# A change to a kernel

A Trainium2 kernel in raw Bass. Each change is traced through the code before it is run; then its result is given, and at the end why.

## The inputs

From the reference program:

~~~python
kernel_name = 'mk_prb_d1_jaxref_r4_4ffff2'
~~~

The reference program's inputs, by name, type and shape:

~~~text
L0_attn_x: float32 [16, 512, 256]
L0_attn_log_lambda: float32 [64]
L0_attn_B_w: float32 [64, 256]
L0_attn_C_w: float32 [256, 64]
L0_attn_D_skip: float32 [256]
L0_attn_ssm_norm_w: float32 [256]
L0_attn_ffn_norm_w: float32 [256]
L0_attn_w1: float32 [688, 256]
L0_attn_w2: float32 [256, 688]
L0_attn_w3: float32 [688, 256]
L0_ffn_gate_w: float32 [32, 256]
L0_ffn_gate_bias: float32 [32]
L0_ffn_w_gate: float32 [32, 128, 256]
L0_ffn_w_up: float32 [32, 128, 256]
L0_ffn_w_down: float32 [32, 256, 128]
L0_ffn_sh_gate: float32 [256, 256]
L0_ffn_sh_up: float32 [256, 256]
L0_ffn_sh_down: float32 [256, 256]
~~~

## The kernel

This version passes the check below. Parts that the changes do not touch are left out, as marked.

~~~python
from contextlib import ExitStack
import concourse.bass as bass
from concourse import mybir
P = 128
F32 = mybir.dt.float32
BF16 = mybir.dt.bfloat16
U32 = mybir.dt.uint32
ALU = mybir.AluOpType
ACT = mybir.ActivationFunctionType
AX_X = mybir.AxisListType.X
ds = bass.ds
D = 256
DC = D // P
N_STATE = 64
D_FF = 688
FT = -(-D_FF // P)
E = 32
# ... lines 18 to 28 left out
GT = 4
G = GT * P
class Steps:
    def __init__(self, eng, sem):
        self.eng, self.sem, self.n = eng, sem, 0
# ... lines 34 to 38 left out
def build(nc, x, log_lambda, BT, CT, D_skip, ssm_w, ssm_w_col, ffn_w_col, w13T, w2T, gateT, gate_bias, wexp,
          shguT, shdT, out):
    T = x.shape[0]
    NT = T // P
    GROUPS = T // G
    HALVES = 2
    HT = NT // HALVES
    HW = HT * E
    NTILE = HT * K + E
    PAIRS = NTILE // 2
    ALL = HALVES * PAIRS
# ... lines 50 to 55 left out
    FIRST = 9
    LATE = range(FIRST, GROUPS)
    QUARTER = HT // 4
    assert GROUPS == 16 and NT == 64 and CH == 8 and NTILE % 2 == 0
# ... lines 60 to 65 stand in the diff
            return ctx.enter_context(nc.sbuf_tensor(name, shape, dt))
        def sem(name):
            return ctx.enter_context(nc.semaphore(name))
        def sems(name, n):
            return [sem(f"{name}{j}") for j in range(n)]
        big = sb("big", [P, E * WEXP])
        AT_X = 11264
        AT_ROWS = AT_X + 4 * GT * D
        assert AT_ROWS + HT * ROW == E * WEXP
        xr = [big[:, AT_X + j * GT * D:AT_X + (j + 1) * GT * D].rearrange("p (t d) -> p t d", d=D) for j in range(4)]
        xe = sb("xe", [P, HT * ROW])
        rows_of = [big[:, AT_ROWS:].rearrange("p (t w) -> p t w", w=ROW), xe[:, :].rearrange("p (t w) -> p t w", w=ROW)]
        gathered_at = [xe[:, j * K * D:(j + 1) * K * D].rearrange("p (k d) -> p k d", d=D) for j in range(RING)]
        part_tile = [xe[:, (RING * K + j) * D:(RING * K + j + 1) * D] for j in range(RING)]
        w13 = sb("w13", [P, 2, DC, D_FF])
# ... lines 81 to 89 stand in the diff
        bias_row = sb("bias_row", [P, E])
        loglam = sb("loglam", [N_STATE, 1])
        lam = sb("lam", [N_STATE, 1])
        lam_b = sb("lam_b", [N_STATE, G])
        ident = sb("ident", [P, P])
        before = sb("before", [P, P], BF16)
        ones_bf = sb("ones_bf", [P, P], BF16)
        zeros_bf = sb("zeros_bf", [P, P], BF16)
        ln_eps = sb("ln_eps", [P, 1])
        rms_eps = sb("rms_eps", [P, 1])
        slots = sb("slots", [P, NT, K], U32)
        te_row = sb("te_row", [1, 2 * HALVES * NTILE], U32)
        te_u = sb("te_u", [P, 2, TE_C], U32)
        bn6 = sb("bn6", [P, 2, GT, 6])
        mv = sb("mv", [P, NT, 2])
        rstd = sb("rstd", [P, NT])
        nmr = sb("nmr", [P, NT])
        rinv = sb("rinv", [P, NT])
        ssz = sb("ssz", [P, GT])
        rz = sb("rz", [P, GT])
# ... lines 110 to 114 left out
        logits = scratch(NT * E)
        scores = scratch(NT * E)
        sc, work, sel, table, wt = (scratch(HW) for _ in range(5))
# ... lines 118 to 121 left out
        top_slots = scratch(HT * K)
        ne, ntf, endt, base, nt_f, ones_e, full_f, full, unused_f, unused_i = (scratch(E) for _ in range(10))
        nt_u, full_u, unused_u = nt_f.bitcast(U32), full_f.bitcast(U32), unused_i.bitcast(U32)
        in_part = nt_f
        den = scratch(HT)
# ... lines 127 to 131 left out
        pad_starts = [scratch(E).bitcast(U32) for _ in range(HALVES)]
        ssmw_row = wt[:, 0:D]
        hi01, lo01, hi23, lo23 = (work[:, k * HT * NG:(k + 1) * HT * NG] for k in range(4))
        gs, rank, beats = (sel[:, k * HT * NG:(k + 1) * HT * NG] for k in range(3))
        gs_tg, rank_tg, beats_tg = (a.rearrange("p (t g) -> p t g", g=NG) for a in (gs, rank, beats))
        def te(a):
# ... lines 138 to 144 stand in the diff
            at[0] += n
# ... lines 146 to 152 stand in the diff
        at_zT = at[0]
        zT = take(DC * G).rearrange("p (c n) -> p c n", c=DC)
        HR = 3
        h = [take(G) for _ in range(HR)]
        gate = [take(G) for _ in range(2)]
        part_early = [take(GT * D).rearrange("p (t d) -> p t d", d=D) for _ in range(2)]
# ... lines 159 to 165 stand in the diff
        eg = [take(2 * P).rearrange("p (s n) -> p s n", n=P) for _ in range(2)]
        assert at[0] <= at_zT
        at[0] = at_zT
        ey = [take(2 * D).rearrange("p (s d) -> p s d", d=D) for _ in range(RING)]
        wgu = [take(4 * INNER * 2).rearrange("p (s w) -> p s w", s=2) for _ in range(2)]
        eh = [take(2 * P).rearrange("p (s n) -> p s n", n=P) for _ in range(2)]
        xn_late = big[:, 0:GT * D].rearrange("p (t d) -> p t d", d=D)
        part_late = [big[:, (1 + j) * GT * D:(2 + j) * GT * D].rearrange("p (t d) -> p t d", d=D) for j in range(3)]
        ps = ctx.enter_context(nc.psum_tensor("ps", [P, 8, 512], F32))
        x_loaded = sems("x_loaded", 4)
        router_loaded = sem("router_loaded")
# ... lines 177 to 185 left out
        a0_xn_dve = sem("a0_xn_dve")
        a0_xn_act = sem("a0_xn_act")
# ... lines 188 to 194 stand in the diff
        scores_ready = sem("scores_ready")
        rms_x_ready = sem("rms_x_ready")
        bT_folded = sem("bT_folded")
# ... lines 198 to 203 left out
        padded = sems("padded", HALVES)
# ... lines 205 to 207 left out
        te_stored = sems("te_stored", HALVES)
        te_loaded = sem("te_loaded")
# ... lines 210 to 218 stand in the diff
        x_used = sem("x_used")
        rms_z_ready = sem("rms_z_ready")
# ... lines 221 to 223 left out
        gu_ready = sem("gu_ready")
        gate_ready = sem("gate_ready")
# ... lines 226 to 228 left out
        part_stored = sems("part_stored", 2)
        scattered = [sems(f"scattered{h_}_", 4) for h_ in range(HALVES)]
        wexp_loaded = sem("wexp_loaded")
        rows_loaded = sems("rows_loaded", RING)
# ... lines 233 to 239 left out
        ey_act = sem("ey_act")
        ey_dve = sem("ey_dve")
        ey_stored = sems("ey_stored", RING)
        gathered = sems("gathered", RING)
        part_loaded = sems("part_loaded", RING)
# ... lines 245 to 251 stand in the diff
        def group_rows(t, g):
            return t[g * G:(g + 1) * G, :].rearrange("(t p) d -> p t d", p=P)
# ... lines 254 to 264 left out
        def combine_after(n):
            return [i for i in range(HT) if PAIRS + 6 + i * 13 // 3 == n]
# ... lines 267 to 273 left out
        def _(sp):
            def load_x(n, g):
                sp.dma_start(xr[n % 4], group_rows(x, g)).then_inc(x_loaded[n % 4], 16)
            def load_x_a0(n):
                if n >= 4:
# ... lines 279 to 288 stand in the diff
                             (cT[:, :], CT), (ffnw_col[:, :], ffn_w_col),
                             (shgu[:, :, :, :], shguT), (w13[:, :, :, :], w13T),
                             (w2[:, 0:FT - 1, :], w2T[0:(FT - 1) * P, :].rearrange("(f p) d -> p f d", p=P)),
                             (w2[0:D_FF - (FT - 1) * P, FT - 1, :], w2T[(FT - 1) * P:, :]),
                             (shd[:, :, :], shdT)):
# ... lines 294 to 299 stand in the diff
                             .rearrange("(t p) w -> p t w", p=P),
                             pad_row.unsqueeze(1).to_broadcast([P, E, ROW])).then_inc(padded[half], 16)
# ... lines 302 to 307 left out
            def turn_tile_experts(half):
# ... lines 309 to 312 left out
                for k in range(2):
                    at_row = (k * HALVES + half) * NTILE
                    sp.dma_start(te_row[:, at_row:at_row + NTILE], te_dram[half, k:k + 1, 0:NTILE]
                                 ).then_inc(te_loaded, 16)
            def load_wexp(lo, hi):
                sp.dma_start(big[:, lo:hi], wexp[:, lo:hi]).then_inc(wexp_loaded, 16)
# ... lines 319 to 330 stand in the diff
                    store_padding(1, range(E))
                if g == 4:
# ... lines 333 to 339 left out
            sp.wait_ge(x_used, FIRST)
            load_wexp(AT_X, AT_ROWS)
            sp.wait_ge(xposed, FIRST)
# ... lines 343 to 345 left out
            store_part(FIRST - 1)
# ... lines 347 to 355 left out
            sp.wait_ge(zposed, FIRST)
            sp.wait_ge(gu_ready, CH * (FIRST - 1) + 2)
            sp.wait_ge(rms_z_ready, FIRST)
            for n in range(RING):
                load_rows(n)
            for par in range(2):
                sp.wait_ge(part_stored[par], 16 * len(range(par, FIRST, 2)))
            for n in range(ALL):
                sp.wait_ge(ey_act, n + 1)
                sp.wait_ge(ey_dve, n + 1)
# ... lines 366 to 368 left out
                if n + RING < ALL:
# ... lines 370 to 374 left out
            assert not combine_after(ALL - 2) and not combine_after(ALL - 1)
            sp.wait_ge(wgu_ready, ALL)
            for g in range(FIRST, FIRST + 4):
# ... lines 378 to 384 stand in the diff
                        sp.wait_ge(x_used, g + 1)
                        load_x(g + 4, g + 4)
            for t in range(GT):
                store_out((GROUPS - 1) * GT + t)
            for q in range(RING):
                sp.wait_ge(out_stored[q], 16 * (NT // RING))
        @block.gpsimd
        def _(pool):
            step = Steps(pool, pool_step)
            step.done(nc.gpsimd.memset(ident[:, :], 0.0))
# ... lines 395 to 398 left out
            nc.gpsimd.memset(rms_eps[:, :], RMS_EPS)
            step.wait()
            nc.gpsimd.affine_select(out=ident[:, :], in_=ident[:, :], compare_op=ALU.not_equal, fill=1.0, base=0,
# ... lines 402 to 409 left out
            nc.gpsimd.memset(restart_et.rearrange("p (e t) -> p e t", t=HT)[:, :, 0:1], 0.0
# ... lines 411 to 418 left out
            for half in range(HALVES):
# ... lines 420 to 422 left out
                for t in range(HT):
                    for k in range(K):
                        pool.indirect_dma_start(
                            out=sorted_rows[half],
                            out_offset=bass.IndirectOffsetOnAxis(ap=slots[:, half * HT + t, k:k + 1], axis=0),
                            in_=rows_of[half][:, t, :], in_offset=None).then_inc(scattered[half][t // QUARTER], 16)
            scattered_all(pool, 1)
            for half in range(HALVES):
                results_stored(pool, PAIRS * (half + 1))
                for i in range(half * HT, (half + 1) * HT):
# ... lines 433 to 437 left out
                            in_offset=bass.IndirectOffsetOnAxis(ap=slots[:, i, k:k + 1], axis=0)
                        ).then_inc(gathered[i % RING], 16)
# ... lines 440 to 446 stand in the diff
                nc.scalar.activation(rstd[:, g * GT:(g + 1) * GT], mv[:, g * GT:(g + 1) * GT, 1], ACT.Sqrt,
                                     bias=ln_eps[:, :]).then_inc(std_ready, 1)
            def a0_normalise(g):
                act.wait_ge(nmr_ready, g + 1)
                for t in range(GT // 2, GT):
                    i = g * GT + t
                    last = nc.scalar.activation(xn_a0(g)[:, t, :], xr[g % 4][:, t, :],
                                                ACT.Identity, bias=nmr[:, i:i + 1], scale=rstd[:, i:i + 1])
# ... lines 455 to 457 left out
            def a0_copy(g):
                act.wait_ge(a0_xposed, g + 1)
                for c in range(DC):
                    last = nc.scalar.activation(a0_xT[g % 2][:, c, :], ps[:, 2 * (g % 2) + c, :], ACT.Copy)
# ... lines 462 to 468 stand in the diff
                                     ).then_inc(logits_kept, 1)
            for g in range(-3, GROUPS):
                if 0 <= g + 2 < GROUPS:
                    a0_normalise(g + 2)
                if 0 <= g + 1 < GROUPS:
                    a0_copy(g + 1)
                if 0 <= g + 3 < GROUPS:
                    a0_std(g + 3)
                if g >= 0:
# ... lines 478 to 485 stand in the diff
                for c in range(DC):
                    last = nc.scalar.activation(xT[:, c, :], ps[:, c, :], ACT.Copy)
                last.then_inc(xT_ready, 1)
            def rms_z(n):
# ... lines 490 to 494 left out
                nc.scalar.activation(ssz[:, :], ssz[:, :], ACT.Sqrt, bias=rms_eps[:, :], scale=1.0 / D
                                     ).then_inc(rms_z_ready, 1)
            def zT_copy(n):
                act.wait_ge(zposed, n + 1)
                for c in range(DC):
                    last = nc.scalar.activation(zT[:, c, :], ps[:, c, :], ACT.Copy)
                last.then_inc(zT_ready, 1)
            def gate_tile(g, s):
# ... lines 503 to 507 left out
                nc.scalar.activation(gate[s % 2][0:m, :], ps[0:m, 2 + 2 * (s % 2), :], ACT.Silu
                                     ).then_inc(gate_ready, 1)
            def act_group(g, more):
                for s in range(CH):
                    gate_tile(g, s)
                    if more and s == 1:
                        xT_copy(g + 1)
                    if more and s == 5:
                        rms_z(g + 1)
                if more:
                    zT_copy(g + 1)
            xT_copy(0)
            act.wait_ge(consts_loaded, 16 * CONSTS)
            nc.scalar.activation(lam[:, :], loglam[:, :], ACT.Sigmoid).then_inc(lam_ready, 1)
# ... lines 522 to 527 stand in the diff
            regs = [[act.alloc_register(f"act_expert{j}_{k}") for k in range(4)] for j in range(3)]
            def load_experts(n):
                act.load(regs[n // 2 % 3], te_row[0:1, HALVES * NTILE + 2 * n:HALVES * NTILE + 2 * n + 4])
            def rT_copy(n):
                act.wait_ge(rposed, n + 1)
                nc.scalar.activation(rT[n % 2], ps[:, n % 2, :], ACT.Copy).then_inc(rT_ready, 1)
            def e_gate(n):
                act.wait_ge(egu_ready, n + 1)
                nc.scalar.activation(
                    eg[n % 2], ps[:, 2 + n % 2, :].rearrange("p (s u i) -> p s u i", s=2, u=2)[:, :, 0, :], ACT.Silu
                ).then_inc(eg_ready, 1)
            def e_out(n):
# ... lines 540 to 543 left out
                nc.scalar.activation(ey[n % RING][:, 0, :], ps[:, 4 + 2 * (n % 2), 0:D], ACT.Copy,
                                     scale=rows[n % RING][:, 0, ds(e + D, 1)]).then_inc(ey_act, 1)
            act.wait_ge(te_loaded, 16 * 2 * HALVES)
            for par in range(2):
                act.wait_ge(part_stored[par], 16 * len(range(par, FIRST, 2)))
            rT_copy(0)
            for n in range(ALL):
# ... lines 551 to 553 left out
                if n + 1 < ALL:
# ... lines 555 to 557 left out
            e_out(ALL - 1)
            act.wait_ge(ey_dve, ALL)
            xT_copy(FIRST)
            results_stored(act, ALL)
            rms_z(FIRST)
            zT_copy(FIRST)
            for g in LATE:
                act_group(g, g + 1 < GROUPS)
        @block.vector
        def _(dve):
            step = Steps(dve, dve_step)
            tt, tsc = nc.vector.tensor_tensor, nc.vector.tensor_scalar
            def do(ins):
                step.done(ins)
                step.wait()
            def a0_stats(g):
# ... lines 574 to 577 left out
                for t in range(GT):
                    last = nc.vector.bn_aggr(mv[:, g * GT + t, :], bn6[:, g % 2, t, :])
                do(last)
                dve.sem_inc(var_ready, 1)
            def normalise(dst, src, g, tiles):
                for t in range(tiles):
                    i = g * GT + t
                    last = tsc(dst[:, t, :], src[:, t, :], rstd[:, i:i + 1], nmr[:, i:i + 1], ALU.mult, ALU.add)
                return last
            def a0_normalise(g):
                of_g = slice(g * GT, (g + 1) * GT)
                dve.wait_ge(std_ready, g + 1)
                do(nc.vector.reciprocal(rstd[:, of_g], rstd[:, of_g]))
                do(nc.vector.scalar_tensor_tensor(nmr[:, of_g], mv[:, of_g, 0], -1.0, rstd[:, of_g],
                                                  ALU.mult, ALU.mult))
# ... lines 593 to 603 stand in the diff
                do(tt(te(sc), scores_of(half), bias_row[:, :].unsqueeze(1).to_broadcast([P, HT, E]), ALU.add))
                v = [sc.rearrange("p (n j) -> p n j", j=EG)[:, :, j] for j in range(EG)]
# ... lines 606 to 609 left out
            def r_groups():
# ... lines 611 to 614 left out
                do(tt(gs, gs, hi01, ALU.add))
# ... lines 616 to 618 left out
            def r_ranks(s):
                do(tt(beats_tg[:, :, 0:NG - s], gs_tg[:, :, 0:NG - s], gs_tg[:, :, s:NG], ALU.is_ge))
                do(tt(rank_tg[:, :, s:NG], rank_tg[:, :, s:NG], beats_tg[:, :, 0:NG - s], ALU.add))
                do(tt(rank_tg[:, :, 0:NG - s], rank_tg[:, :, 0:NG - s], beats_tg[:, :, 0:NG - s], ALU.subtract))
            def r_mask():
                do(tsc(beats, rank, float(TOP_GROUPS), None, ALU.is_lt))
                do(tt(masked.rearrange("p (n j) -> p n j", j=EG), sc.rearrange("p (n j) -> p n j", j=EG),
                      beats.unsqueeze(2).to_broadcast([P, HT * NG, EG]), ALU.mult))
# ... lines 627 to 634 left out
            def r_select():
                step.wait()
                tt(sel_et.rearrange("p (e t) -> p t e", t=HT), te(repl), te(masked), ALU.not_equal
# ... lines 638 to 650 left out
            def r_bases(half):
# ... lines 652 to 667 left out
                tsc(pad_starts[half], full, float(P), None, ALU.mult).then_inc(starts_ready, 1)
# ... lines 669 to 728 left out
                    r_bases(half)
            def a1_norm(g):
# ... lines 731 to 745 stand in the diff
                                                          rinv[:, n * GT + t:n * GT + t + 1],
                                                          skip_w[:, :], ALU.mult, ALU.mult)
                do(last)
                do(tt(z, z, xn_of(n), ALU.add))
                dve.wait_ge(y_ready, n + 1)
                for b in range(2):
                    last = tt(x1[:, 2 * b:2 * b + 2, :], z[:, 2 * b:2 * b + 2, :],
                              ps[:, b, :].rearrange("p (t d) -> p t d", d=D), ALU.add)
                last.then_inc(x1_ready, 1)
                dve.wait_ge(x1_ready, n + 1)
                dve.wait_ge(x_loaded[n % 4], 16 * ((GROUPS + n) // 4 + 1))
                if 2 <= n < FIRST:
                    dve.wait_ge(part_stored[n % 2], 16 * (n // 2))
                tt(part_of(n), x_of(n), x1, ALU.add).then_inc(x_used, 1)
            def make_z(n):
                dve.wait_ge(rms_z_ready, n + 1)
                do(nc.vector.reciprocal(rz[:, :], ssz[:, :]))
                for t in range(GT):
                    last = tsc(z[:, t, :], x1[:, t, :], rz[:, t:t + 1], None, ALU.mult)
                last.then_inc(z_ready, 1)
            def h_tile(g, s):
# ... lines 767 to 771 left out
                tt(h[c % HR][0:m, :], gate[s % 2][0:m, :], ps[0:m, 3 + 2 * (s % 2), :], ALU.mult).then_inc(h_made, 1)
            def finish_part(g):
                dve.wait_ge(down_done, CH * (g + 1))
                for b in range(2):
                    last = tt(part_of(g)[:, 2 * b:2 * b + 2, :], part_of(g)[:, 2 * b:2 * b + 2, :],
                              ps[:, 6 + b, :].rearrange("p (t d) -> p t d", d=D), ALU.add)
# ... lines 778 to 780 left out
            def combine(i):
                y = gathered_at[i % RING]
                dve.wait_ge(gathered[i % RING], 16 * K * (i // RING + 1))
                do(tt(y[:, 0:4, :], y[:, 0:4, :], y[:, 4:8, :], ALU.add))
                do(tt(y[:, 0:2, :], y[:, 0:2, :], y[:, 2:4, :], ALU.add))
                do(tt(y[:, 0, :], y[:, 0, :], y[:, 1, :], ALU.add))
# ... lines 787 to 791 left out
                tt(y[:, 0, :], y[:, 0, :], rest, ALU.add).then_inc(summed, 1)
            def dve_group(g, more):
                if more:
                    a1_norm(g + 1)
                for s in range(CH):
                    h_tile(g, s)
                    if g < FIRST:
                        route(g, s)
# ... lines 800 to 807 stand in the diff
                    if more and s == 6:
                        make_z(g + 1)
# ... lines 810 to 826 stand in the diff
            for c in range(DC):
                for m in range(2):
                    last = tsc(w13[:, m, c, :], w13[:, m, c, :], ffnw_col[:, c:c + 1], None, ALU.mult)
# ... lines 830 to 835 stand in the diff
            experts = [[dve.alloc_register(f"dve_expert{j}_{k}") for k in range(4)] for j in range(3)]
            def load_tables(n):
                dve.load(offsets[n // 2 % 3], te_row[0:1, 2 * n:2 * n + 4])
                dve.load(experts[n // 2 % 3], te_row[0:1, HALVES * NTILE + 2 * n:HALVES * NTILE + 2 * n + 4])
# ... lines 840 to 846 left out
            def e_hidden(n):
# ... lines 848 to 850 left out
                tt(eh[n % 2], eg[n % 2], ps[:, 2 + n % 2, :].rearrange("p (s u i) -> p s u i", s=2, u=2)[:, :, 1, :],
                   ALU.mult).then_inc(eh_ready, 1)
            def e_out(n):
# ... lines 854 to 857 left out
                tsc(ey[n % RING][:, 1, :], ps[:, 5 + 2 * (n % 2), 0:D], rows[n % RING][:, 1, ds(e + D, 1)], None,
                    ALU.mult).then_inc(ey_dve, 1)
            dve.wait_ge(te_loaded, 16 * 2 * HALVES)
            dve.wait_ge(wexp_loaded, 16 * WEXP_LOADS)
            for par in range(2):
                dve.wait_ge(part_stored[par], 16 * len(range(par, FIRST, 2)))
            load_tables(0)
            copy_weights(0)
            for n in range(ALL):
                if n + 1 < ALL:
# ... lines 868 to 873 left out
                for i in combine_after(n):
                    combine(i)
# ... lines 876 to 882 stand in the diff
            results_stored(dve, ALL)
            for g in LATE:
                dve_group(g, g + 1 < GROUPS)
            for t in range(GT):
                combine((GROUPS - 1) * GT + t)
        @block.tensor
        def _(pe):
            mm, tp = nc.tensor.matmul, nc.tensor.transpose
            def a0_transpose(g):
                pe.wait_ge(a0_xn_dve, g + 1)
                pe.wait_ge(a0_xn_act, g + 1)
                src = rows_of[g // 8][:, g % 8 * GT:(g % 8 + 1) * GT, 0:D]
                for c in range(DC):
                    for t in range(GT):
                        last = tp(ps[:, 2 * (g % 2) + c, t * P:(t + 1) * P], src[:, t, c * P:(c + 1) * P], ident[:, :])
                last.then_inc(a0_xposed, 1)
# ... lines 899 to 922 stand in the diff
                mm(ps[:, 2 + 2 * b, :], ones_bf[:, :], cols, start=True, stop=True)
                mm(ps[:, 3 + 2 * b, :], before[:, :], cols, start=True, stop=True).then_inc(ranks_ready, 1)
            def transpose_group(src, posed):
                for c in range(DC):
                    for t in range(GT):
                        last = tp(ps[:, c, t * P:(t + 1) * P], src[:, t, c * P:(c + 1) * P], ident[:, :])
                last.then_inc(posed, 1)
            def transpose_x(n):
                if n in LATE:
                    pe.wait_ge(xn_ready, n - FIRST + 1)
                transpose_group(xn_of(n), xposed)
# ... lines 934 to 951 stand in the diff
                    last = mm(ps[:, t // 2, (t % 2) * D:(t % 2 + 1) * D], hs[:, t * P:(t + 1) * P], cT[:, :],
                              start=True, stop=True)
                last.then_inc(y_ready, 1)
            def gu_product(g, s):
# ... lines 956 to 959 left out
                src = xT if s < 2 else zT
                w = shgu if s < 2 else w13
                lo = P * (s if s < 2 else s - 2)
                for u in range(2):
                    for c in range(DC):
                        last = mm(ps[0:m, 2 + 2 * (s % 2) + u, :], w[:, u, c, lo:lo + m], src[:, c, :],
                                  start=c == 0, stop=c == DC - 1)
                last.then_inc(gu_ready, 1)
            def down_product(g, s):
                c = CH * g + s
                pe.wait_ge(h_made, c + 1)
                if s == 0:
                    if g > 0:
                        pe.wait_ge(part_ready, g)
                    for b in range(2):
                        mm(ps[:, 6 + b, :], zeros_bf[:, :],
                           ident[:, :].bitcast(BF16).unsqueeze(1).to_broadcast([P, 2, 2 * P]), start=True, stop=False)
                m = f_rows(s)
                w = shd[:, s, :] if s < 2 else w2[0:m, s - 2, :]
                for t in range(GT):
                    last = mm(ps[:, 6 + t // 2, (t % 2) * D:(t % 2 + 1) * D], h[c % HR][0:m, t * P:(t + 1) * P], w,
                              start=False, stop=s == CH - 1 and t % 2 == 1)
                last.then_inc(down_done, 1)
            def pe_group(g, more):
                for s in range(CH):
# ... lines 985 to 987 left out
                        pe.wait_ge(zT_ready, g + 1)
                    gu_product(g, s)
# ... lines 990 to 1000 stand in the diff
                if more:
                    transpose_z(g + 1)
                down_product(g, CH - 1)
                if g in (0, 3):
                    pe.wait_ge(sel_et_ready, g // 3 + 1)
                    pe.wait_ge(h_made, CH * (g + 1))
                    rank_product(g // 3, 0)
# ... lines 1008 to 1021 stand in the diff
            def load_offsets(n):
                pe.load(regs[n // 2 % 3], te_row[0:1, 2 * n:2 * n + 4])
            def r_transpose(n):
                pe.wait_ge(rows_loaded[n % RING], 16 * (n // RING + 1))
                for s in range(2):
                    for c in range(DC):
                        j = 2 * s + c
                        last = tp(ps[:, n % 2, j * P:(j + 1) * P], rows[n % RING][:, s, c * P:(c + 1) * P], ident[:, :])
                last.then_inc(rposed, 1)
            def e_gu(n):
                pe.wait_ge(rT_ready, n + 1)
                pe.wait_ge(wgu_ready, n + 1)
                for s in range(2):
                    for u in range(2):
                        for c in range(DC):
                            at_w = (2 * c + u) * INNER
                            last = mm(ps[:, 2 + n % 2, (2 * s + u) * P:(2 * s + u + 1) * P],
                                      wgu[n % 2][:, s, at_w:at_w + INNER],
                                      rT[n % 2][:, (2 * s + c) * P:(2 * s + c + 1) * P],
                                      start=c == 0, stop=c == DC - 1)
                last.then_inc(egu_ready, 1)
            def e_down(n):
                if n >= 2:
                    pe.wait_ge(ey_act, n - 1)
                    pe.wait_ge(ey_dve, n - 1)
                pe.wait_ge(eh_ready, n + 1)
                for s in range(2):
                    at_w = pe.snap(regs[n // 2 % 3][2 * (n % 2) + s], min_val=0, max_val=(E - 1) * WEXP)
                    last = mm(ps[:, 4 + 2 * (n % 2) + s, 0:D], eh[n % 2][:, s, :], big[:, ds(at_w + 2 * D, D)],
                              start=True, stop=True)
                last.then_inc(ey_ready, 1)
            pe.wait_ge(te_loaded, 16 * 2 * HALVES)
            pe.wait_ge(zT_ready, FIRST)
            pe.wait_ge(part_ready, FIRST)
            r_transpose(0)
            pe.wait_ge(wexp_loaded, 16 * WEXP_LOADS)
            for n in range(ALL):
# ... lines 1059 to 1061 left out
                if n + 1 < ALL:
                    r_transpose(n + 1)
                if n >= 1:
# ... lines 1065 to 1072 stand in the diff
            pe.wait_ge(ey_dve, ALL)
            for g in LATE:
                pe_group(g, g + 1 < GROUPS)
def kernel(**inputs):
# ... lines 1077 to 1083 left out
    gu = gu.reshape(DC, P, E, 2 * INNER).transpose(1, 2, 0, 3).reshape(P, E, DC * 2 * INNER)
    wexp = np.concatenate([gu, a["f_w_down"].transpose(2, 0, 1)], axis=2).reshape(P, E * WEXP)
    arrays = {
        "x": a["x"].reshape(-1, D),
        "log_lambda": a["log_lambda"],
        "BT": split(a["B_w"].T),
        "CT": a["C_w"].T,
        "D_skip": a["D_skip"],
        "ssm_w": a["ssm_norm_w"],
        "ssm_w_col": a["ssm_norm_w"].reshape(DC, P).T,
        "ffn_w_col": a["ffn_norm_w"].reshape(DC, P).T,
        "w13T": np.stack([split(a["w1"].T), split(a["w3"].T)], axis=1),
        "w2T": a["w2"].T,
        "gateT": split(a["f_gate_w"].T),
# ... lines 1098 to 1104 left out
    args = [nc.dram_tensor(k, v.shape, mybir.dt.from_np(v.dtype), kind="ExternalInput").ap()
            for k, v in arrays.items()]
    out = nc.dram_tensor("out", arrays["in_x"].shape, F32, kind="ExternalOutput").ap()
# ... lines 1108 to 1110 left out
~~~

## The check

Each version is built for the chip and then run in the instruction-level simulator with its race detector on. The run must end, and the outputs must be finite and agree with the reference within bounds. A version can fail by a data race, a semaphore race, a deadlock, NaN or inf, wrong values, a read of memory that it has not written, or a refusal by the build. The simulator fills memory that was never written with NaN and refuses most reads of bytes that still belong to an earlier tile.

## Change 1, to the kernel above

~~~diff
--- before.py
+++ after.py
@@ -60,6 +60,8 @@
     sorted_rows = [nc.dram_tensor(f"sorted_rows{h_}", [SPAN, ROW], F32).ap() for h_ in range(HALVES)]
     results = [nc.dram_tensor(f"results{h_}", [NSLOT, D], F32).ap() for h_ in range(HALVES)]
     parts = nc.dram_tensor("parts", [T, D], F32).ap()
+    bu_dram = nc.dram_tensor("bu_dram", [GROUPS, N_STATE, G], F32).ap()
+    rinv_dram = nc.dram_tensor("rinv_dram", [NT, P], F32).ap()
     te_dram = nc.dram_tensor("te_dram", [HALVES, 2, P * TE_C], U32).ap()
     with ExitStack() as ctx:
         def sb(name, shape, dt=F32):
@@ -81,9 +83,8 @@
         w2 = sb("w2", [P, FT, D])
         shgu = sb("shgu", [P, 2, DC, SHARED])
         shd = sb("shd", [P, SHARED // P, D])
-        bT = sb("bT", [P, DC, N_STATE])
+        first_w = sb("first_w", [P, DC, N_STATE + E])
         cT = sb("cT", [N_STATE, D])
-        gT = sb("gT", [P, DC, E])
         skip_w = sb("skip_w", [P, D])
         ssmw_col = sb("ssmw_col", [P, DC])
         ffnw_col = sb("ffnw_col", [P, DC])
@@ -138,7 +139,7 @@
             return a.rearrange("p (t e) -> p t e", e=E)
         def scores_of(h):
             return te(scores)[:, h * HT:(h + 1) * HT, :]
-        ARENA = 9472
+        ARENA = 9728
         arena = sb("arena", [P, ARENA])
         at[0] = 0
         def take(n):
@@ -146,7 +147,7 @@
             assert at[0] <= ARENA
             return arena[:, at[0] - n:at[0]]
         xT = take(DC * G).rearrange("p (c n) -> p c n", c=DC)
-        bu = take(GT * N_STATE).rearrange("p (t n) -> p t n", n=N_STATE)
+        bu = take(G)[0:N_STATE, :]
         hs = take(G)[0:N_STATE, :]
         x1 = take(GT * D).rearrange("p (t d) -> p t d", d=D)
         z = take(GT * D).rearrange("p (t d) -> p t d", d=D)
@@ -159,7 +160,8 @@
         assert at[0] == ARENA
         at[0] = at_zT
         a0_xT = [take(DC * G).rearrange("p (c n) -> p c n", c=DC) for _ in range(2)]
-        a0_lT = [take(G)[0:E, :] for _ in range(2)]
+        a0_first = [take(G)[0:N_STATE + E, :] for _ in range(2)]
+        rinvT = take(P)[0:HT, :]
         at[0] = 0
         rows = [take(2 * ROW).rearrange("p (s w) -> p s w", w=ROW) for _ in range(RING)]
         rT = [take(2 * D) for _ in range(2)]
@@ -188,7 +190,13 @@
         a0_xposed = sem("a0_xposed")
         a0_xT_ready = sem("a0_xT_ready")
         a0_products_ready = sem("a0_products_ready")
-        a0_lT_ready = sem("a0_lT_ready")
+        a0_first_ready = sem("a0_first_ready")
+        bu_stored = sems("bu_stored", 2)
+        rinv_ready = sem("rinv_ready")
+        rinv_posed = sem("rinv_posed")
+        rinvT_ready = sem("rinvT_ready")
+        rinv_stored = sem("rinv_stored")
+        bu_loaded = sem("bu_loaded")
         a0_logits_ready = sem("a0_logits_ready")
         logits_kept = sem("logits_kept")
         ms_x_ready = sem("ms_x_ready")
@@ -210,9 +218,6 @@
         xn_ready = sem("xn_ready")
         xposed = sem("xposed")
         xT_ready = sem("xT_ready")
-        bu_ready = sem("bu_ready")
-        bu_scaled = sem("bu_scaled")
-        buT_ready = sem("buT_ready")
         hs_ready = sem("hs_ready")
         y_ready = sem("y_ready")
         x1_ready = sem("x1_ready")
@@ -245,7 +250,8 @@
         summed = sem("summed")
         out_stored = sems("out_stored", RING)
         block = ctx.enter_context(nc.Block())
-        CONSTS = 13
+        FIRSTS = 3
+        CONSTS = 11
         WEXP_LOADS = 1 + 1 + 4
         def f_rows(s):
             return P if s < CH - 1 else D_FF - (FT - 1) * P
@@ -279,10 +285,25 @@
                     sp.wait_ge(a0_xn_dve, n - 3)
                     sp.wait_ge(a0_xn_act, n - 3)
                 load_x(n, n % GROUPS)
+            def store_bu(g):
+                sp.wait_ge(a0_first_ready, g + 1)
+                sp.dma_start(bu_dram[g], a0_first[g % 2][0:N_STATE, :]).then_inc(bu_stored[g % 2], 16)
+            def store_rinv(half):
+                sp.wait_ge(rinvT_ready, half + 1)
+                sp.dma_start(rinv_dram[half * HT:(half + 1) * HT, :], rinvT).then_inc(rinv_stored, 16)
+            def load_bu(n):
+                sp.wait_ge(bu_stored[n % 2], 16 * (n // 2 + 1))
+                sp.wait_ge(rinv_stored, 16 * (n // 8 + 1))
+                if n:
+                    sp.wait_ge(y_ready, n)
+                sp.dma_start(bu, bu_dram[n]).then_inc(bu_loaded, 16)
+                sp.dma_start(hs, rinv_dram[n * GT:(n + 1) * GT, :].rearrange("t p -> (t p)").partition_broadcast(N_STATE)
+                             ).then_inc(bu_loaded, 16)
             for n in range(8):
                 load_x_a0(n)
-            for dst, src in ((bT[:, :, :], BT), (ssmw_col[:, :], ssm_w_col),
-                             (skip_w[:, :], D_skip.partition_broadcast(P)),
+                if n >= 5:
+                    store_bu(n - 5)
+            for dst, src in ((skip_w[:, :], D_skip.partition_broadcast(P)),
                              (ssmw_row, ssm_w.partition_broadcast(P)),
                              (loglam[:, :], log_lambda.rearrange("(n a) -> n a", a=1)),
                              (bias_row[:, :], gate_bias.partition_broadcast(P)),
@@ -294,6 +315,14 @@
                 sp.dma_start(dst, src).then_inc(consts_loaded, 16)
             for n in range(8, GROUPS + 4):
                 load_x_a0(n)
+                if n < GROUPS + 3:
+                    store_bu(n - 5)
+                if n == 14:
+                    store_rinv(0)
+            load_bu(0)
+            for g in range(GROUPS - 2, GROUPS):
+                store_bu(g)
+            store_rinv(1)
             sp.wait_ge(routing_consts_made, 1)
             for half in range(HALVES):
                 sp.dma_start(sorted_rows[half][HT * K * P:NSLOT, :]
@@ -319,12 +348,15 @@
             def store_part(g):
                 sp.wait_ge(part_ready, g + 1)
                 sp.dma_start(group_rows(parts, g), part_of(g)).then_inc(part_stored[g % 2], 16)
+            load_bu(1)
             store_padding(0, range(E // 2))
             for g in range(FIRST - 1):
                 if g + 4 < FIRST:
                     sp.wait_ge(x_used, g + 1)
                     load_x(g + 4, g + 4)
                 store_part(g)
+                if g + 2 < FIRST:
+                    load_bu(g + 2)
                 if g == 1:
                     turn_tile_experts(0)
                 if g == 3:
@@ -378,7 +410,12 @@
                 load_x(g, g)
             for i in range(HT, HT + GT):
                 load_part(i)
+            sp.wait_ge(ey_act, ALL)
+            sp.wait_ge(ey_dve, ALL)
+            load_bu(FIRST)
             for g in LATE:
+                if g + 1 < GROUPS:
+                    load_bu(g + 1)
                 for t in range(GT):
                     store_out((g - 1) * GT + t)
                     if t == 2 and g + 4 < GROUPS:
@@ -440,7 +477,9 @@
         @block.scalar
         def _(act):
             step = Steps(act, act_step)
-            act.dma_start(gT[:, :, :], gateT).then_inc(router_loaded, 16)
+            act.dma_start(first_w[:, :, N_STATE:], gateT).then_inc(router_loaded, 16)
+            act.dma_start(first_w[:, :, 0:N_STATE], BT).then_inc(router_loaded, 16)
+            act.dma_start(ssmw_col[:, :], ssm_w_col).then_inc(router_loaded, 16)
             act.wait_ge(consts_made, 1)
             def a0_std(g):
                 act.wait_ge(var_ready, g + 1)
@@ -462,7 +501,19 @@
                 last.then_inc(a0_xT_ready, 1)
             def a0_copy_products(g):
                 act.wait_ge(a0_products_ready, g + 1)
-                nc.scalar.activation(a0_lT[g % 2], ps[0:E, 4 + g % 2, :], ACT.Copy).then_inc(a0_lT_ready, 1)
+                if g >= 2:
+                    act.wait_ge(bu_stored[g % 2], 16 * (g // 2))
+                nc.scalar.activation(a0_first[g % 2], ps[0:N_STATE + E, 4 + g % 2, :], ACT.Copy
+                                     ).then_inc(a0_first_ready, 1)
+            def rms_x(half):
+                of = slice(half * HT, (half + 1) * HT)
+                act.wait_ge(ms_x_ready, half + 1)
+                nc.scalar.activation(rinv[:, of], rinv[:, of], ACT.Sqrt, bias=rms_eps[:, :]).then_inc(rms_x_ready, 1)
+            def copy_rinv(half):
+                act.wait_ge(rinv_posed, half + 1)
+                if half:
+                    act.wait_ge(rinv_stored, 16)
+                nc.scalar.activation(rinvT, ps[0:HT, 6, 2 * P:3 * P], ACT.Copy).then_inc(rinvT_ready, 1)
             def a0_keep_logits(g):
                 act.wait_ge(a0_logits_ready, g + 1)
                 nc.scalar.activation(logits[:, g * GT * E:(g + 1) * GT * E], ps[:, 6 + g % 2, 0:GT * E], ACT.Copy
@@ -478,8 +529,13 @@
                     a0_copy_products(g)
                 if g >= 1:
                     a0_keep_logits(g - 1)
-            act.wait_ge(ms_x_ready, 1)
-            nc.scalar.activation(rinv[:, :], rinv[:, :], ACT.Sqrt, bias=rms_eps[:, :]).then_inc(rms_x_ready, 1)
+                if g == 6:
+                    rms_x(0)
+                if g == 8:
+                    copy_rinv(0)
+                if g == GROUPS - 2:
+                    rms_x(1)
+            copy_rinv(1)
             a0_keep_logits(GROUPS - 1)
             def xT_copy(n):
                 act.wait_ge(xposed, n + 1)
@@ -522,6 +578,9 @@
             act.wait_ge(logits_kept, GROUPS)
             nc.scalar.activation(scores, logits, ACT.Sigmoid).then_inc(scores_ready, 1)
             rms_z(0)
+            for par in range(2):
+                act.wait_ge(bu_stored[par], 16 * GROUPS // 2)
+            act.wait_ge(rinv_stored, 16 * HALVES)
             zT_copy(0)
             for g in range(FIRST):
                 act_group(g, g + 1 < FIRST)
@@ -593,11 +652,31 @@
                 dve.sem_inc(nmr_ready, 1)
                 normalise(rows_of[g // 8][:, g % 8 * GT:(g % 8 + 1) * GT, 0:D], xr[g % 4], g, GT // 2
                           ).then_inc(a0_xn_dve, 1)
+            def rms_x(half):
+                of = slice(half * HT, (half + 1) * HT)
+                do(tt(rinv[:, of], mv[:, of, 1], rstd[:, of], ALU.mult))
+                tt(rinv[:, of], rinv[:, of], rstd[:, of], ALU.mult).then_inc(ms_x_ready, 1)
+            def invert_rms_x(half):
+                of = slice(half * HT, (half + 1) * HT)
+                dve.wait_ge(rms_x_ready, half + 1)
+                nc.vector.reciprocal(rinv[:, of], rinv[:, of]).then_inc(rinv_ready, 1)
             for g in range(-4, GROUPS - 2):
                 if g + 2 >= 0:
                     a0_normalise(g + 2)
                 if g + 4 < GROUPS:
                     a0_stats(g + 4)
+                if g == -3:
+                    dve.wait_ge(router_loaded, 16 * FIRSTS)
+                    for c in range(DC):
+                        last = tsc(first_w[:, c, 0:N_STATE], first_w[:, c, 0:N_STATE], ssmw_col[:, c:c + 1], None,
+                                   ALU.mult)
+                    last.then_inc(bT_folded, 1)
+                if g == 5:
+                    rms_x(0)
+                if g == 6:
+                    invert_rms_x(0)
+            rms_x(1)
+            invert_rms_x(1)
             def r_pairs(half):
                 dve.wait_ge(scores_ready, 1)
                 dve.wait_ge(routing_consts_made, 1)
@@ -731,15 +810,10 @@
                 if g in LATE:
                     dve.wait_ge(x_loaded[g % 4], 16 * ((GROUPS + g) // 4 + 1))
                     normalise(xn_late, x_of(g), g, GT).then_inc(xn_ready, 1)
-            def bu_scale(n):
-                dve.wait_ge(bu_ready, n + 1)
-                tt(bu, ps[:, 0, 0:GT * N_STATE].rearrange("p (t n) -> p t n", n=N_STATE),
-                   rinv[:, n * GT:(n + 1) * GT].unsqueeze(2).to_broadcast([P, GT, N_STATE]), ALU.mult
-                   ).then_inc(bu_scaled, 1)
             def scan(n):
-                dve.wait_ge(buT_ready, n + 1)
-                nc.vector.tensor_tensor_scan(hs, lam_b[:, :], ps[0:N_STATE, 1, :], 0.0, ALU.mult, ALU.add
-                                             ).then_inc(hs_ready, 1)
+                dve.wait_ge(bu_loaded, 32 * (n + 1))
+                do(tt(bu, bu, hs, ALU.mult))
+                nc.vector.tensor_tensor_scan(hs, lam_b[:, :], bu, 0.0, ALU.mult, ALU.add).then_inc(hs_ready, 1)
             def make_x1(n):
                 for t in range(GT):
                     last = nc.vector.scalar_tensor_tensor(z[:, t, :], xn_of(n)[:, t, :],
@@ -800,8 +874,6 @@
                     elif s % 2 == 1:
                         combine((g - 1) * GT + s // 2)
                     if more and s == 2:
-                        bu_scale(g + 1)
-                    if more and s == 3:
                         scan(g + 1)
                     if more and s == 4:
                         make_x1(g + 1)
@@ -810,17 +882,10 @@
                 finish_part(g)
                 if g < FIRST:
                     route_late(g)
-            do(tt(rinv[:, :], mv[:, :, 1], rstd[:, :], ALU.mult))
-            tt(rinv[:, :], rinv[:, :], rstd[:, :], ALU.mult).then_inc(ms_x_ready, 1)
             dve.wait_ge(consts_loaded, 16 * CONSTS)
-            for c in range(DC):
-                last = tsc(bT[:, c, :], bT[:, c, :], ssmw_col[:, c:c + 1], None, ALU.mult)
-            last.then_inc(bT_folded, 1)
             do(nc.vector.memset(lam_b[:, :], 1.0))
             do(tt(skip_w[:, :], skip_w[:, :], ssmw_row, ALU.mult))
-            dve.wait_ge(rms_x_ready, 1)
-            do(nc.vector.reciprocal(rinv[:, :], rinv[:, :]))
-            bu_scale(0)
+            dve.wait_ge(rinv_ready, 2)
             dve.wait_ge(lam_ready, 1)
             do(tsc(lam_b[:, :], lam_b[:, :], lam[:, :], None, ALU.mult))
             scan(0)
@@ -830,6 +895,9 @@
             last.then_inc(w13_folded, 1)
             make_x1(0)
             make_z(0)
+            for par in range(2):
+                dve.wait_ge(bu_stored[par], 16 * GROUPS // 2)
+            dve.wait_ge(rinv_stored, 16 * HALVES)
             for g in range(FIRST):
                 dve_group(g, g + 1 < FIRST)
             offsets = [[dve.alloc_register(f"dve_offset{j}_{k}") for k in range(4)] for j in range(3)]
@@ -876,7 +944,6 @@
             e_out(ALL - 1)
             dve.wait_ge(ey_act, ALL)
             a1_norm(FIRST)
-            bu_scale(FIRST)
             scan(FIRST)
             make_x1(FIRST)
             make_z(FIRST)
@@ -899,24 +966,35 @@
             def a0_router(g):
                 pe.wait_ge(a0_xT_ready, g + 1)
                 for c in range(DC):
-                    last = mm(ps[0:E, 4 + g % 2, :], gT[:, c, :], a0_xT[g % 2][:, c, :], start=c == 0, stop=c == DC - 1)
+                    last = mm(ps[0:N_STATE + E, 4 + g % 2, :], first_w[:, c, :], a0_xT[g % 2][:, c, :], start=c == 0, stop=c == DC - 1)
                 last.then_inc(a0_products_ready, 1)
             def a0_logits(g):
-                pe.wait_ge(a0_lT_ready, g + 1)
+                pe.wait_ge(a0_first_ready, g + 1)
+                if g == 8:
+                    pe.wait_ge(rinvT_ready, 1)
                 if g >= 2:
                     pe.wait_ge(logits_kept, g - 1)
                 for t in range(GT):
-                    last = tp(ps[:, 6 + g % 2, t * E:(t + 1) * E], a0_lT[g % 2][:, t * P:(t + 1) * P], ident[0:E, 0:E])
+                    last = tp(ps[:, 6 + g % 2, t * E:(t + 1) * E], a0_first[g % 2][N_STATE:, t * P:(t + 1) * P],
+                              ident[N_STATE:N_STATE + E, N_STATE:N_STATE + E])
                 last.then_inc(a0_logits_ready, 1)
             pe.wait_ge(consts_made, 1)
-            pe.wait_ge(router_loaded, 16)
+            def turn_rinv(half):
+                pe.wait_ge(rinv_ready, half + 1)
+                pe.wait_ge(logits_kept, 8 * half + 7)
+                tp(ps[0:HT, 6, 2 * P:3 * P], rinv[:, half * HT:(half + 1) * HT], ident[:, :]).then_inc(rinv_posed, 1)
+            pe.wait_ge(router_loaded, 16 * FIRSTS)
             a0_transpose(0)
+            pe.wait_ge(bT_folded, 1)
             for g in range(GROUPS):
                 if g + 1 < GROUPS:
                     a0_transpose(g + 1)
                 a0_router(g)
                 if g >= 1:
                     a0_logits(g - 1)
+                if g == 8:
+                    turn_rinv(0)
+            turn_rinv(1)
             a0_logits(GROUPS - 1)
             def rank_product(half, b):
                 cols = sel_et[:, 512 * b:512 * (b + 1)]
@@ -934,18 +1012,6 @@
             def transpose_z(n):
                 pe.wait_ge(z_ready, n + 1)
                 transpose_group(z, zposed)
-            def bu_product(n):
-                pe.wait_ge(xT_ready, n + 1)
-                for t in range(GT):
-                    for c in range(DC):
-                        last = mm(ps[:, 0, t * N_STATE:(t + 1) * N_STATE], xT[:, c, t * P:(t + 1) * P],
-                                  bT[:, c, :], start=c == 0, stop=c == DC - 1)
-                last.then_inc(bu_ready, 1)
-            def bu_transpose(n):
-                pe.wait_ge(bu_scaled, n + 1)
-                for t in range(GT):
-                    last = tp(ps[0:N_STATE, 1, t * P:(t + 1) * P], bu[:, t, :], ident[:, :])
-                last.then_inc(buT_ready, 1)
             def y_product(n):
                 pe.wait_ge(hs_ready, n + 1)
                 for t in range(GT):
@@ -990,11 +1056,8 @@
                     if more and s == 1:
                         pe.wait_ge(zT_ready, g + 1)
                         transpose_x(g + 1)
-                    if more and s == 2:
-                        bu_product(g + 1)
                     if more and s == 3:
-                        bu_transpose(g + 1)
-                    if more and s == 4:
+                        pe.wait_ge(xT_ready, g + 2)
                         y_product(g + 1)
                     if s >= 1:
                         down_product(g, s - 1)
@@ -1008,14 +1071,13 @@
                     rank_product(g // 3, 1)
             pe.wait_ge(a0_xT_ready, GROUPS)
             transpose_x(0)
-            pe.wait_ge(bT_folded, 1)
             pe.wait_ge(consts_loaded, 16 * CONSTS)
-            bu_product(0)
-            bu_transpose(0)
+            pe.wait_ge(xT_ready, 1)
             y_product(0)
             pe.wait_ge(w13_folded, 1)
             transpose_z(0)
             pe.wait_ge(logits_kept, GROUPS)
+            pe.wait_ge(rinvT_ready, 2)
             for g in range(FIRST):
                 pe_group(g, g + 1 < FIRST)
             regs = [[pe.alloc_register(f"offset{j}_{k}") for k in range(4)] for j in range(3)]
@@ -1065,8 +1127,7 @@
                     e_down(n - 1)
             e_down(ALL - 1)
             transpose_x(FIRST)
-            bu_product(FIRST)
-            bu_transpose(FIRST)
+            pe.wait_ge(xT_ready, FIRST + 1)
             y_product(FIRST)
             transpose_z(FIRST)
             pe.wait_ge(ey_act, ALL)
~~~

### Trace

1. Hunks in order.
- DRAM `bu_dram` [16,64,512] and `rinv_dram` [64,128] are added.
- `bT` and `gT` merge into `first_w` [P,2,96].
- ARENA goes 9472 to 9728, and `bu` becomes [64,512].
- `a0_lT` becomes `a0_first` [96,512] x2, and `rinvT` [32,128] is added.
- Semaphores: the three `bu`/`buT` ones go; `bu_stored` x2, `bu_loaded` and four `rinv` ones come. CONSTS is 11 and FIRSTS is 3.
- SP gains `store_bu`, `store_rinv` and `load_bu`.
- ACT gets two more loads, `rms_x` and `copy_rinv` (bank 6).
- DVE gets `rms_x` by halves and an early fold; `scan` reads SBUF.
- PE gets a 96-row product (banks 4/5), logits from partitions 64..95, and `turn_rinv` (bank 6). `y_product` moves to s==3.

2. Arena. xT takes 0..1024, bu ..1536, hs ..2048, x1 ..3072, z ..4096, so at_zT=4096. Then zT 1024, h 1536, gate 1024 and part_early 2048 give 9728, which satisfies `assert at[0] == ARENA`. The a0 overlay relative to at_zT is a0_xT 0..2048, a0_first 2048..3072, rinvT 3072..3200. The old arena gives 3840 for rows+rT+eg, whose assert now compares with 4096.

3. SBUF bytes per partition: big 98304, xe 36864, w13 11008, w2 6144, shgu 4096, shd 2048, first_w 768, cT 1024, skip_w 1024, the two cols 16, bias_row 128, loglam/lam 8, lam_b 2048, ident 512, three bf16 squares 768, eps 8, slots 2048, te_row 4608, te_u 24 (TE_C taken as 3), bn6 192, mv 512, rstd/nmr/rinv 768, ssz/rz 32, arena 38912. The sum is 211864. Rounding the small ones to 32 bytes would add about 200. The SBUF page of the Trainium skill gives about 208 KiB usable, 212992. Scratch appears to lie in `big` below AT_X=11264. Any further tensor in lines 110 to 114 is unseen. It fits by roughly 900 bytes on the printed lines.

4. Constants. Two entries leave the SP list (bT, ssmw_col), so 13-2=11. ACT issues three loads on `router_loaded`; DVE and PE both wait for the total of 48. DVE folds `first_w[:, c, 0:64]` at g=-3, and PE waits `bT_folded` before `a0_router(0)`. No read is early.

5. Are the new PE operands legal? The product has stationary [128,96] and output `ps[0:96, 4+g%2, :]`, one bank. Logits read `a0_first[g % 2][N_STATE:]`, partitions 64..95, with `ident[64:96,64:96]`, a true identity on the same rows, and row start 64 is a permitted tile. Can this row tile collide with the full-height `turn_rinv` in bank 6? `turn_rinv(0)` waits `logits_kept` 7, so logits(6) was already copied; logits(7) goes to bank 7; logits(8) waits `rinvT_ready` 1. The second time it waits 15, so logits(14) is gone, and logits(15) uses bank 7. `down_product` in bank 6 is behind `rinvT_ready` 2. Closed.

6. Reuse of `a0_first`. ACT writes slot 0 at g=0, 2, ..., 14. At g=2 it waits `bu_stored[0]` 16; at g=14 it waits 112. The PE read of slot g is ordered by ACT's `a0_keep_logits(g)` in iteration g+1. So stores on one parity never overlap, and every partial count has one meaning.

7. Does SP block the pipeline? `store_bu(k)` runs at n=k+5, after x(k+5) was issued. It needs ACT iteration k, which needs normalise(k+2), copy(k+1) and std(k+3), hence only x(k+3). For k=0 the four unconditional loads suffice. In the middle, ACT at g=8 wants `bu_stored[0]` 64, that is `store_bu(6)` at n=11, which needs xn 8, already made. `store_bu(13)` is at n=18; 14 and 15 follow `load_bu(0)`, whose waits are 16 and 16. These close.

8. The rinv cycle. DVE at g=5 has finished `a0_normalise(7)`, so tiles 0..31 have mv and rstd; `ms_x_ready`=1. ACT `rms_x(0)` ends iteration 6; that iteration needs nmr(8), made by DVE at the start of its g=6 before `invert_rms_x(0)` blocks. PE turns at g=8 after logits(7); ACT iteration 8 keeps logits(7) and then copies. SP stores at n=14. For half 1, DVE leaves its loop after g=13 with normalise(15), ACT runs `rms_x(1)` at 14, PE turns after its loop on `logits_kept` 15 (kept in ACT iteration 15), and `copy_rinv(1)` waits `rinv_stored` 16 before overwriting rinvT. PE emits logits(15) only afterwards, and ACT keeps it afterwards too. The orders agree.

9. `load_bu(n)` puts two DMAs on `bu_loaded`. Can 32*(n+1) be met early by a later pair? The next pair waits `y_ready` n+1, which follows `hs_ready` n+1, which follows DVE's wait. Only one pair is in flight, and the full total is awaited, as the DMA page of the Trainium skill requires. That wait also frees hs (read by PE) and bu (read by DVE). For n=8, `rinv_stored` 32 covers rows 32..35.

10. Calls: 0; 1 before padding; 2..8 in SP g=0..6; 9 before LATE; 10..15 in g=9..14. Each index occurs once. Could SP be too late? `load_bu(g+2)` follows `store_part(g)`, and `scan(g+2)` belongs to dve_group(g+1), so there is no cycle. In LATE, `load_bu(g+1)` precedes `store_out` of combines made in group g; `y_ready` g+1 was produced in group g-1, or for g=9 by the single call `y_product(FIRST)`.

11. The late overlay: bu and hs cover rows[1..3]. Before `load_bu(9)`, SP waits `ey_act` and `ey_dve` ALL; those follow the PE transposes and both scale reads. In the other direction, `load_rows` waits `zposed` 9, after y_product(8). The internals of `load_part` are left out; it covers tiles 32..35, whose slot predecessors are combined inside DVE's expert loop.

12. Do early group writes hit pending stores? gate[0] covers a0_first[1], gate[1] covers rinvT, h[2] covers a0_first[0]. ACT waits both `bu_stored` at 128 and `rinv_stored` at 32 before `zT_copy(0)` and all gates; DVE waits the same before dve_group(0). `make_x1(0)` writes part_early earlier, but that begins at relative 3584, past 3200. The output of `rms_z` is in an omitted line.

13. Removed blocks. `bu_product` used to wait `xT_ready` before banks 0/1 were overwritten. Now `pe.wait_ge(xT_ready, g + 2)` stands before `y_product(g + 1)`, with 1 and FIRST+1 at the two single calls. y at s==3 waits scan(g+1), issued at DVE s==2, which needs only tiles already produced. `make_x1` reads at s==4.

14. Values. `rinv_dram[t,p]` is rinv[p,t]; flattened (t p) matches token order t*P+p in a0_xT. The product of folded B and normalised x is scaled per token after the contraction, the same algebra. `do(tt(bu, bu, hs, ...))` completes before the scan overwrites hs, and the two inputs start in the same quadrant.

15. Weighing: no fault survives. The riskiest new access is the reload of hs and bu over live data, closed by `sp.wait_ge(y_ready, n)` and, late, the two ey waits. Residual doubt lies in SBUF slack and omitted lines. The forecast is a pass.

Verdict before the run: it passes the check (chance of passing: 84 in 100).

### Result

The version passed the check. It also gave the right result on a Trainium2 chip.

## Why change 1 passed

A near version failed with a data race:

~~~text
RaceCondition: Single-core race (core 0)
WRITE(arena) without proper synchronization with prior op READ(arena) that updates bu_stored1 to 128, but this WRITE only waited on bu_stored1 >= 112. The prior op is SDMA packets on HWDGE queue of SP (qSPDynamicHW) engines 0,1,2,3,4,5,6,7,8,9,10,11,12,13,14,15 (#49 on engine 0).
Prior Instruction I-152 :  SP DMACopy wait:S[a0_first_ready]>=16 out=[dt.float32@bu_dram_set+491520:[[512, 64], [1, 512]]] in=[dt.float32@arena_set+6656:[[9728, 64], [1, 512]]] queue=qSPDynamicHW mode=Copy oob_is_err=True cce_op=AluOpType.bypass single_packet=False ant_dge_precooked=False  update:S[bu_stored1]+=16
[cut]
~~~

From that version to this one:

~~~diff
--- before.py
+++ after.py
@@ -349,11 +349,13 @@
                 sp.wait_ge(part_ready, g + 1)
                 sp.dma_start(group_rows(parts, g), part_of(g)).then_inc(part_stored[g % 2], 16)
+            load_bu(1)
             store_padding(0, range(E // 2))
             for g in range(FIRST - 1):
-                load_bu(g + 1)
                 if g + 4 < FIRST:
                     sp.wait_ge(x_used, g + 1)
                     load_x(g + 4, g + 4)
                 store_part(g)
+                if g + 2 < FIRST:
+                    load_bu(g + 2)
                 if g == 1:
                     turn_tile_experts(0)
@@ -577,4 +579,7 @@
             nc.scalar.activation(scores, logits, ACT.Sigmoid).then_inc(scores_ready, 1)
             rms_z(0)
+            for par in range(2):
+                act.wait_ge(bu_stored[par], 16 * GROUPS // 2)
+            act.wait_ge(rinv_stored, 16 * HALVES)
             zT_copy(0)
             for g in range(FIRST):
@@ -891,4 +896,7 @@
             make_x1(0)
             make_z(0)
+            for par in range(2):
+                dve.wait_ge(bu_stored[par], 16 * GROUPS // 2)
+            dve.wait_ge(rinv_stored, 16 * HALVES)
             for g in range(FIRST):
                 dve_group(g, g + 1 < FIRST)
~~~

The risky place is the arena overlay after pass A0. `a0_first[1]` starts at 4096 + 2048 + 512 = 6656, exactly where `gate[0]` starts (4096 + 1024 + 1536). `h[2]` (6144) covers `a0_first[0]`, and `gate[1]` (7168) covers `rinvT`.

In the near version, the read reported in I-152 is `store_bu(15)`: it waits `a0_first_ready` at 16, reads arena+6656 and brings `bu_stored1` to 128. The unordered write had seen only 112, the value ACT waits for in `a0_copy_products(15)` (16 * 7). The message cuts off the writer; it is likely ACT's first SiLU into `gate[0]`.

This version adds, before `zT_copy(0)`, `act.wait_ge(bu_stored[par], 16 * GROUPS // 2)`, which is 128 on each parity, and `rinv_stored` at 32. The same waits stand on DVE before `dve_group(0)`, ahead of the `h` writes. Whether the ACT waits alone would satisfy the detector was not run.

The deciding rule is that an engine may overwrite the source of a DMA only once it knows that DMA complete, here by a wait on its full completion count. The message shows the checker enforcing it, and the Trainium skill's DMA page says only the full increment shows that all the data has landed. The moved `load_bu` calls do not touch these bytes.

The trace in hindsight. Step 12 decided it: it placed `gate[0]` on `a0_first[1]`, `gate[1]` on `rinvT` and `h[2]` on `a0_first[0]`, and named the 128 and 32 waits on both engines. Step 15, however, ranked the `hs`/`bu` reload as riskiest, while the near version broke at step 12's place.

Recounted: 211864 bytes, ARENA 9728, 11 constants, waits of 112 and 128, and `load_bu` indices 0 to 15 once each.

Step 3 assumed TE_C and did not see lines 110 to 114; step 11 left `load_part` open; step 12 left the output of `rms_z` open. The pass settles that the build has room and that the simulator saw no race in those lines. The correct chip result is a separate observation.

To carry over. When a buffer that a DMA stores from shares an arena with later tiles, check that each engine's first overwrite follows a wait for the last store's full count, here 128 per parity, because the waits inside the ring stop one store short.
